# A change to a kernel

A Trainium2 kernel in raw Bass. Each change is traced through the code before it is run; then its result is given, and at the end why.

## The inputs

From the reference program:

~~~python
kernel_name = 'mk_prb_d1_jaxref_r8_15db8b'
_drawn_inputs = setup_inputs
def setup_inputs(seed: int=0):
    np.random.seed(seed)
    _w = jnp.asarray
    def _L0_attn_setup():
        import jax, jax.numpy as jnp
        import numpy as np
        B, S, D, H = (4, 256, 128, 16)
        DK = D // H
        def apply_rope(x, pos, inv_freq):
            sincos = pos[:, :, None].astype(jnp.float32) * inv_freq
            sin = jnp.repeat(jnp.sin(sincos), 2, axis=-1)[:, None]
            cos = jnp.repeat(jnp.cos(sincos), 2, axis=-1)[:, None]
            x_rot = jnp.stack([-x[..., 1::2], x[..., ::2]], axis=-1).reshape(x.shape)
            return x * cos + x_rot * sin
        key = jax.random.key(seed)
        ks = jax.random.split(key, 5)
        scale = 1.0 / np.sqrt(D)
        x = jax.random.normal(ks[0], (B, S, D), dtype=jnp.float32)
        W_q = jax.random.normal(ks[1], (D, D), dtype=jnp.float32) * scale
        W_k = jax.random.normal(ks[2], (D, D), dtype=jnp.float32) * scale
        W_v = jax.random.normal(ks[3], (D, D), dtype=jnp.float32) * scale
        W_o = jax.random.normal(ks[4], (D, D), dtype=jnp.float32) * scale
        return {'x': x, 'W_q': W_q, 'W_k': W_k, 'W_v': W_v, 'W_o': W_o}
    _L0_attn_in = _L0_attn_setup()
    def _L0_ffn_setup():
        import jax, jax.numpy as jnp
        import numpy as np
        E, K, D, F = (8, 2, 128, 512)
        EPS = 1e-06
        B, S = (2, 128)
        key = jax.random.key(seed)
        ks = jax.random.split(key, 6)
        s_in = 1.0 / np.sqrt(D)
        s_mid = 1.0 / np.sqrt(F)
        return {'x': jax.random.normal(ks[0], (B, S, D), dtype=jnp.float32), 'Wg': jax.random.normal(ks[1], (D, E), dtype=jnp.float32) * s_in, 'gamma': jnp.ones((E, D), dtype=jnp.float32), 'beta': jnp.zeros((E, D), dtype=jnp.float32), 'W1': jax.random.normal(ks[2], (E, D, F), dtype=jnp.float32) * s_in, 'b1': jnp.zeros((E, F), dtype=jnp.float32), 'W2': jax.random.normal(ks[3], (E, F, D), dtype=jnp.float32) * s_mid, 'b2': jnp.zeros((E, D), dtype=jnp.float32)}
    _L0_ffn_in = _L0_ffn_setup()
    _d = {'L0_attn_x': _L0_attn_in['x'], 'L0_attn_W_q': _L0_attn_in['W_q'], 'L0_attn_W_k': _L0_attn_in['W_k'], 'L0_attn_W_v': _L0_attn_in['W_v'], 'L0_attn_W_o': _L0_attn_in['W_o'], 'L0_ffn_Wg': _L0_ffn_in['Wg'], 'L0_ffn_gamma': _L0_ffn_in['gamma'], 'L0_ffn_beta': _L0_ffn_in['beta'], 'L0_ffn_W1': _L0_ffn_in['W1'], 'L0_ffn_b1': _L0_ffn_in['b1'], 'L0_ffn_W2': _L0_ffn_in['W2'], 'L0_ffn_b2': _L0_ffn_in['b2']}
    _x0 = _d['L0_attn_x']
    _d['L0_attn_x'] = jax.random.normal(jax.random.fold_in(jax.random.key(seed), 1), (4, 1024, 128), dtype=_x0.dtype)
    del _x0
    return _d
def setup_inputs(seed=0):
    import zlib
    import numpy as np
    out = dict(_drawn_inputs(seed))
    spreads = {'L0_ffn_gamma': (1.0, 0.2),
     'L0_ffn_beta': (0.0, 0.316),
     'L0_ffn_b1': (0.0, 0.319),
     'L0_ffn_b2': (0.0, 0.1)}
    factors = {}
    for name, (base, spread) in spreads.items():
        noise = np.random.default_rng([zlib.crc32(name.encode()), seed]).standard_normal(out[name].shape)
        drawn = base * np.exp(spread * noise) if base else spread * noise
        out[name] = jnp.asarray(drawn.astype(out[name].dtype))
    for name, factor in factors.items():
        out[name] = (out[name] * factor).astype(out[name].dtype)
    return out
~~~

## The kernel

This version passes the check below. Parts that the changes do not touch are left out, as marked.

~~~python
import math
from contextlib import ExitStack
import numpy as np
import concourse.bass as bass
from concourse import mybir
F32 = mybir.dt.float32
F32R = mybir.dt.float32r
BF16 = mybir.dt.bfloat16
I32 = mybir.dt.int32
U32 = mybir.dt.uint32
ALU = mybir.AluOpType
ACT = mybir.ActivationFunctionType
AX = mybir.AxisListType
P = 128
B, S, D = 4, 1024, 128
H, DK = 16, 8
E, F = 8, 512
T = B * S // P
TB = S // P
CH = 512
KB = S // P
FC = F // P
VW = DK + 1
QUADS = H // 4 * B
PER_QUAD = 2 * KB
PER_BATCH = 4 * PER_QUAD
STEPS = B * PER_BATCH
UNITS = 4
COPIES = 4
HIGH_BITS = -4096
ROPE_ORDER = ((0, 0), (0, 1), (1, 1), (1, 0))
SLOT_TILES = 71
TILE_BUFFERS = 4
SCATTER_LAG = TILE_BUFFERS + 2
NAME_FROM = 5
FIRST_ROW = 2 * TB * NAME_FROM
GROUP = 8
GROUPS = 2 * T // GROUP
W_LEN = F + F + FC + 2 + D
W2_AT, B1_AT, GA_AT, BE_AT, B2_AT = F, 2 * F, 2 * F + FC, 2 * F + FC + 1, 2 * F + FC + 2
LATE_E = 4
SCALE = 1.0 / math.sqrt(DK)
SAFE = 60.0
SWAPPED = [i ^ 1 for i in range(32)]
WO_AT, COLUMNS_AT = 3, 5
TURN_AT = {6: (1, 0), 7: (1, 1), 9: (2, 0), 11: (2, 1), 13: (3, 0), 15: (3, 1)}
VALUES_AT = {7 + k: (1 + k // 4, k % 4) for k in range(4 * (B - 1))}
TOP_AT = {4: 0, 11: 1, 15: 2, 19: 3}
XH_AT = 18
ROUTE_AT, RANKS_AT, PLACE_AT, SLOTS_AT = 20, 21, 23, 24
MARK_AT = {27 + 2 * g: g for g in range(GROUPS)}
INVERT_AT = {30 + 2 * g: g for g in range(GROUPS)}
TOKENS_AT = 46
PLAIN_AT = {46 + 2 * r: (1, r) for r in range(4)}
PLAIN_AT.update({PER_BATCH * b + 37 + 4 * r: (b + 1, r) for b in range(1, B - 1) for r in range(4)})
SPLIT_AT = {n + 1: piece for n, piece in PLAIN_AT.items()}
SQUARE_AT = {n + 3: piece for n, piece in PLAIN_AT.items()}
PROJECT_AT = {PER_BATCH * (b + 1) + 3 + 2 * h: (b, h) for b in range(B - 1) for h in range(2)}
PROJECT_AT[STEPS - 4] = (B - 1, 0)
LONG_IN = range(36, 62)
FFN_FROM = 54
FREE_STEPS = [n for n in range(FFN_FROM, STEPS) if n not in PLAIN_AT and n not in PROJECT_AT]
TWO_STEPS = (((0, FC), None), (None, (0, FC)))
THREE_STEPS = (((0, 3), None), ((3, FC), (0, 2)), (None, (2, FC)))
FIRST, SECOND, WEIGHTS_AT = {}, {}, {}
used = 0
for t in range(SLOT_TILES):
    n = FREE_STEPS[used]
    wide = n > PER_BATCH and n % PER_BATCH in LONG_IN and FREE_STEPS[used + 1] == n + 1
    for one, two in THREE_STEPS if wide else TWO_STEPS:
        if one:
            FIRST[FREE_STEPS[used]] = (t, *one)
        if two and t > 0:
            SECOND[FREE_STEPS[used]] = (t - 1, *two)
        used += 1
    if t + 2 < SLOT_TILES:
        WEIGHTS_AT[FREE_STEPS[used - 1]] = t + 2
SECOND[FREE_STEPS[used]] = (SLOT_TILES - 1, 0, FC)
LEAVES_BANK = [n for n in SECOND if n not in FIRST and n % KB]
NORM_AT = {min(n for n in LEAVES_BANK if n >= max(m for m in SQUARE_AT if SQUARE_AT[m][0] == b) + 1): b
           for b in range(1, B)}
FLAG_AT = {min(m for m in LEAVES_BANK if m >= n + 2): b for n, b in NORM_AT.items()}
BRANCH_AT = 61
LOAD_AT = max(SECOND) + 2
MERGE_AT = {LOAD_AT + 4 + 3 * b: b for b in range(B)}
def bank_uses():
    count, use = [0, 0], {}
    def take(k, *piece):
        count[k] += 1
        use[piece] = count[k]
    take(0, "turn", 0, 0)
    take(1, "turn", 0, 1)
    take(0, "norm", 0)
    take(0, "bound", 0)
    for n in range(STEPS):
        if n == WO_AT:
            take(0, "wo")
        if n == COLUMNS_AT:
            take(1, "rows")
        if n in TURN_AT:
            take(0, "turn", *TURN_AT[n])
        if n in VALUES_AT:
            take(1, "values", *VALUES_AT[n])
        if n == RANKS_AT:
            take(1, "ranks")
        if n == min(INVERT_AT):
            take(1, "tokens")
        if n in PLAIN_AT:
            take(0, "plain", *PLAIN_AT[n])
        if n in NORM_AT:
            take(0, "norm", NORM_AT[n])
        if n in FLAG_AT:
            take(0, "bound", FLAG_AT[n])
        if n in PROJECT_AT:
            take(0, "out", *PROJECT_AT[n])
        if n == FFN_FROM - 1:
            take(1, "tile", 0)
        if n in FIRST:
            t, c0, c1 = FIRST[n]
            if c0 == 0:
                if t + 1 < SLOT_TILES:
                    take(1, "tile", t + 1)
                take(0, "one", t)
        if n in SECOND:
            t, c0, c1 = SECOND[n]
            if c0 == 0:
                take(1, "two", t)
    take(0, "out", B - 1, 1)
    return use
USE = bank_uses()
def build(nc, x_d, wq_d, wk_d, wv_d, wo_d, wg_d, gamma_d, beta_d, w1_d, b1_d, w2_d, b2_d, cos_d, sin_d, const_d,
          out_d):
    ctx = ExitStack()
    with ctx:
        def sb(name, shape, dt=F32):
            return ctx.enter_context(nc.sbuf_tensor(name, shape, dt))
        def sem(name):
            return ctx.enter_context(nc.semaphore(name))
        xh_d = nc.dram_tensor("normed", [T * P, D], F32, kind="Internal").ap()
        y_d = nc.dram_tensor("token_out", [FIRST_ROW + 2 * T * P, D], F32, kind="Internal").ap()
        x = sb("x", [P, T, D])
        xn = sb("xn", [P, T, D])
        xnT = sb("xnT", [P, T * P])
        v9 = sb("v9", [P, B, KB, H, VW])
        ring = sb("ring", [P, UNITS, 2, CH])
        hl = sb("hl", [P, 2, 2, S])
        stack = [[sb(f"{s}{k}", [P, S]) for s in ("qs", "ks")] for k in range(2)]
        w_all = sb("w_all", [P, E, W_LEN])
        w_flat = w_all[:, :, :].rearrange("p e w -> p (e w)")
        xn_flat = xn[:, :, :].rearrange("p t d -> p (t d)")
        y_in = [home[:, k * 2 * TB * D:(k + 1) * 2 * TB * D] for home in (xn_flat, w_flat) for k in range(2)]
        marks = xn_flat.bitcast(BF16)
        place_mark = [marks[:, k * GROUP * P:(k + 1) * GROUP * P].rearrange("p (i c) -> p i c", i=GROUP)
                      for k in range(2)]
        tile_mark = marks[:, 2 * GROUP * P:2 * GROUP * P + GROUP * SLOT_TILES].rearrange("p (i c) -> p i c", i=GROUP)
        named_at = 3 * GROUP * P
        named = [marks[:, named_at + k * 2 * GROUP * SLOT_TILES:named_at + (k + 1) * 2 * GROUP * SLOT_TILES]
                 .rearrange("p (i v c) -> p i v c", i=GROUP, v=2) for k in range(2)]
        w_tile = [xn_flat[:, k * W_LEN:(k + 1) * W_LEN] for k in range(3)]
        work = sb("work", [P, 18 * P])
        xt = [work[:, k * P:(k + 1) * P] for k in range(TILE_BUFFERS)]
        ys = [work[:, (TILE_BUFFERS + k) * P:(TILE_BUFFERS + k + 1) * P] for k in range(TILE_BUFFERS)]
        xsT = [work[:, k * P:(k + 1) * P] for k in (8, 9)]
        hT = [work[:, (10 + FC * k) * P:(10 + FC * (k + 1)) * P].rearrange("p (c n) -> p c n", c=FC) for k in range(2)]
        cnt = work[:, 0:4 * T * E].rearrange("p (a t e) -> p a t e", a=4, e=E)
# ... lines 166 to 171 left out
        ident, before = const[:, 0:P], const[:, P:2 * P]
# ... lines 173 to 213 left out
        norm_b = sb("norm_b", [1, 3, H])
        flag_f = sb("flag_f", [1, B + 1])
        flag = sb("flag", [1, B], I32)
        shift = sb("shift", [P, S])
        mx = sb("mx", [P, 4 * TB])
        mrow = sb("mrow", [4 * TB, 3, P])
        sc = [ctx.enter_context(nc.psum_tensor(f"sc{k}", [P, 2 * CH], F32)) for k in range(2)]
        acc = [ctx.enter_context(nc.psum_tensor(f"acc{k}", [P, CH], F32)) for k in range(2)]
        bank = [ctx.enter_context(nc.psum_tensor(f"bank{k}", [P, CH], F32)) for k in range(2)]
# ... lines 223 to 240 left out
        gap_ok, gate_exp, pick_ok, slot_ok, owner_ok = (sem(n) for n in ("gap_ok", "gate_exp", "pick_ok", "slot_ok",
                                                                         "owner_ok"))
        base_ok, w_ok, merged, out_ok = (sem(n) for n in ("base_ok", "w_ok", "merged", "out_ok"))
        y_home = [sem(f"y_home{b}") for b in range(B)]
        xt_in = [sem(f"xt_in{k}") for k in range(TILE_BUFFERS)]
# ... lines 246 to 249 left out
        def wait(eng, s, value):
            if value > 0:
                eng.wait_ge(s, value)
        def body_steps(b):
            return range(PER_BATCH * b - 1, PER_BATCH * (b + 1) - 1)
        @block.sync
        def _(sp):
# ... lines 257 to 263 left out
            def load_stack(q, cols, landed):
                g = q % 4
                for s in range(2):
                    for c in range(COPIES):
                        part = c // 2 if s == 0 else c % 2
                        sp.dma_start(stack[q % 2][s][c:P:COPIES, cols], hl[32 * g:32 * g + 32, s, part, cols]
                                     ).then_inc(landed, 16)
# ... lines 271 to 283 left out
            def load_outputs():
                sp.wait_ge(w_ok, SLOT_TILES)
                for k in range(TILE_BUFFERS):
                    sp.wait_ge(y_out[k], 16 * len(range(k, SLOT_TILES, TILE_BUFFERS)))
                for b in range(B):
                    at = FIRST_ROW + 2 * S * b
                    sp.dma_start(y_in[b], y_d[at:at + 2 * S, :].rearrange("(p c) d -> p (c d)", p=P)
                                 ).then_inc(y_home[b], 16)
            def store_max(q):
                b = q // 4
                sp.wait_ge(m_split[b], q % 4 + 1)
                for j in range(4):
                    for i in range(2):
                        sp.dma_start(shift[32 * j + i:32 * j + i + 1, :].rearrange("o (q c) -> o q c", c=P),
                                     mrow[TB * j:TB * (j + 1), 1 + i, :]).then_inc(m_in[b], 16)
            for b in range(B):
                sp.wait_ge(flag_ok, b + 1)
                fast = sp.value_load(flag[0:1, b:b + 1], min_val=0, max_val=1)
                for n in body_steps(b):
                    q, step = (n + 1) // PER_QUAD, (n + 1) % PER_QUAD
                    if step == 0:
                        with sp.If(fast == 0):
                            store_max(q)
                    if step == (2 if (q + 1) % 4 else 8) and 1 <= q < QUADS - 1:
                        sp.wait_ge(low_ok, 4 * ((q + 1) // 4 + 1))
                        sp.wait_ge(s_mm, 2 * PER_QUAD * q)
# ... lines 310 to 317 left out
            for b in range(B):
                sp.wait_ge(merged, b + 1)
                for h in range(2):
                    t = TB * b + 4 * h
# ... lines 322 to 326 left out
        def _(pool):
# ... lines 328 to 343 left out
            for t in range(T):
                if t % 4 == 0:
                    b, h = t // TB, t // 4 % 2
                    pool.wait_ge(bank_taken[1 if t == 4 else 0], USE["turn", b, h])
                nc.gpsimd.tensor_scalar(xn[:, t, :], xn[:, t, :], small[:, 7, t:t + 1], None, ALU.mult
                                        ).then_inc(xh_ok, 1)
# ... lines 350 to 371 left out
        def _(pe):
            def enter_bank(k, *piece):
                wait(pe, bank_taken[k], USE[piece] - 1)
# ... lines 375 to 381 left out
            def turn(b, h):
                if b == 0:
                    pe.wait_ge((xn_dve, xn_act)[h], 4)
                else:
                    pe.wait_ge(xn_pool, TB * (b - 1) + 4 * (h + 1))
                k = h if b == 0 else 0
                enter_bank(k, "turn", b, h)
                for u in range(4):
                    last = nc.tensor.transpose(bank[k][:, u * P:(u + 1) * P], xn[:, TB * b + 4 * h + u, :], ident)
                last.then_inc(bank_full[k], 1)
            def xnT_is_there(b, h):
                pe.wait_ge(bank_taken[1 if (b, h) == (0, 1) else 0], USE["turn", b, h])
            def values_of(dst, b, m):
                for u in range(2):
                    t = TB * b + 2 * m + u
                    last = nc.tensor.matmul(dst[:, u * (D + E):(u + 1) * (D + E)], xnT[:, t * P:(t + 1) * P],
                                            wvg[:, :], start=True, stop=True)
                return last
            def values(b, m):
                xnT_is_there(b, m // 2)
                enter_bank(1, "values", b, m)
                values_of(bank[1], b, m).then_inc(bank_full[1], 1)
            def project_qk(dst, b, c, k):
                return nc.tensor.matmul(dst, wT[:, k, :], xnT[:, b * S + c * CH:b * S + (c + 1) * CH], start=True,
                                        stop=True)
            def plain(b, r):
                c, s = ROPE_ORDER[r]
                enter_bank(0, "plain", b, r)
                project_qk(bank[0][:, :], b, c, 2 * s).then_inc(bank_full[0], 1)
            def head_norms(b):
                enter_bank(0, "norm", b)
                pe.wait_ge(sq_ok, 4 * b + 4)
                for r in range(4):
                    c, s = ROPE_ORDER[r]
                    j = 32 * (2 * s + c)
                    last = nc.tensor.matmul(bank[0][j:j + 32, :], head_of[:, :], square[b][r], start=True, stop=True)
                last.then_inc(bank_full[0], 1)
            def check_bound(b):
                enter_bank(0, "bound", b)
                nc.tensor.transpose(bank[0][0:1, 0:P], norms[:, :], ident).then_inc(bank_full[0], 1)
# ... lines 422 to 474 left out
            def weigh(n):
                qh, kb = n // KB, n % KB
                b, g = qh // 8, qh // 2 % 4
                if kb == 0:
                    wait(pe, acc_out, qh - 1)
                pe.wait_ge(e_ok, 2 * n + 2)
                for j in range(4):
                    last = nc.tensor.matmul(acc[qh % 2][32 * j:32 * j + VW, :], v9[:, b, kb, 4 * g + j, :],
                                            ring[:, (2 * n + j // 2) % UNITS, j % 2, :],
                                            start=(kb == 0), stop=(kb == KB - 1))
                last.then_inc(pv_mm, 1)
            def turn_wo():
                pe.wait_ge(wo_sorted, 1)
                enter_bank(0, "wo")
                nc.tensor.transpose(bank[0][:, 0:D], wo_by_head[:, :], ident).then_inc(bank_full[0], 1)
            def turn_rows():
                pe.wait_ge(rows_in, 48)
                enter_bank(1, "rows")
                nc.tensor.transpose(bank[1][:, 0:48], rows[0:48, :], ident[0:48, 0:48]).then_inc(bank_full[1], 1)
            def ranks():
                pe.wait_ge(pick_ok, 1)
                enter_bank(1, "ranks")
                nc.tensor.matmul(bank[1][:, 0:T * E], before, cnt[:, 0, :, :], start=True, stop=True)
                nc.tensor.matmul(bank[1][:, T * E:2 * T * E], ones[:, :], cnt[:, 0, :, :], start=True, stop=True
                                 ).then_inc(bank_full[1], 1)
            def invert(g):
                pe.wait_ge(mark_ok, g + 1)
                if g == 0:
                    enter_bank(1, "tokens")
                for i in range(GROUP):
                    last = nc.tensor.matmul(bank[1][:, 0:2 * SLOT_TILES], place_mark[g % 2][:, i, :],
                                            named[g % 2][:, i, :, :].rearrange("p v c -> p (v c)"),
                                            start=(g == 0 and i == 0), stop=(g == GROUPS - 1 and i == GROUP - 1))
                last.then_inc(mark_mm if g < GROUPS - 1 else bank_full[1], 1)
            def tile_in(t):
                pe.wait_ge(xt_in[t % TILE_BUFFERS], 16 * (t // TILE_BUFFERS + 1))
                enter_bank(1, "tile", t)
                nc.tensor.transpose(bank[1][:, 0:P], xt[t % TILE_BUFFERS], ident).then_inc(bank_full[1], 1)
            def layer_one(t, c0, c1):
                if c0 == 0:
                    pe.wait_ge(w_ok, t + 1)
                    pe.wait_ge(bank_taken[1], USE["tile", t])
                    enter_bank(0, "one", t)
                for c in range(c0, c1):
                    last = nc.tensor.matmul(bank[0][:, c * P:(c + 1) * P], w_tile[t % 3][:, c * P:(c + 1) * P],
                                            xsT[t % 2], start=True, stop=True)
                if c1 == FC:
                    last.then_inc(bank_full[0], 1)
            def layer_two(t, c0, c1):
                if c0 == 0:
                    pe.wait_ge(bank_taken[0], USE["one", t])
                    enter_bank(1, "two", t)
                for c in range(c0, c1):
                    last = nc.tensor.matmul(bank[1][:, 0:D], hT[t % 2][:, c, :],
                                            w_tile[t % 3][:, W2_AT + c * D:W2_AT + (c + 1) * D],
                                            start=(c == 0), stop=(c == FC - 1))
                if c1 == FC:
                    last.then_inc(bank_full[1], 1)
            def project_out(b, h):
                pe.wait_ge(oT_ok, 2 * b + h + 1)
                enter_bank(0, "out", b, h)
                for i in range(4):
                    last = nc.tensor.matmul(bank[0][:, i * D:(i + 1) * D],
                                            oT[:, h * CH + i * P:h * CH + (i + 1) * P], woT[:, :], start=True,
                                            stop=True)
                last.then_inc(bank_full[0], 1)
# ... lines 541 to 599 left out
            def flag_of(b):
                pe.wait_ge(flag_ok, b + 1)
                return pe.value_load(flag[0:1, b:b + 1], min_val=0, max_val=1)
            def batches(b, fast):
                with pe.If(fast == 1):
                    following = attend(b, False)
                    if b + 1 < B:
                        batches(b + 1, following)
                with pe.Else():
                    for later in range(b, B):
                        attend(later, True)
# ... lines 611 to 614 left out
        def _(act):
# ... lines 616 to 618 left out
            act.dma_start(cos[:, :], cos_d).then_inc(rope_in, 16)
            act.dma_start(sin[:, :], sin_d).then_inc(rope_in, 16)
            act.wait_ge(const_in, 16)
            nc.scalar.activation(small[:, 1, 0:1], ident[:, 0:1], ACT.Exp).then_inc(table_in, 1)
            act.wait_ge(wqk_tr, 1)
            ps = acc[0][:, 0:2 * D].rearrange("p (k d) -> p k d", k=2)
            for s in range(2):
                nc.scalar.copy(wT[:, 2 * s, :], ps[:, s, :]).then_inc(wT_ok, 1)
                two = ps[:, s, :].rearrange("p (i r) -> p i r", r=2)
                rot = wT[:, 2 * s + 1, :].rearrange("p (i r) -> p i r", r=2)
                nc.scalar.copy(rot[:, :, 0], two[:, :, 1]).then_inc(wT_ok, 1)
                nc.scalar.copy(rot[:, :, 1], two[:, :, 0]).then_inc(wT_ok, 1)
            act.wait_ge(wv_tr, 1)
            nc.scalar.copy(wvg[:, 0:D], acc[1][:, 0:D]).then_inc(wvg_ok, 1)
            act.wait_ge(ln_ok, 1)
            for t in range(4, TB):
                nc.scalar.activation(xn[:, t, :], x[:, t, :], ACT.Identity, scale=small[:, 6, t:t + 1],
                                     bias=small[:, 8, t:t + 1]).then_inc(xn_act, 1)
            act.wait_ge(bank_full[1], USE["turn", 0, 1])
            nc.scalar.copy(xnT[:, CH:2 * CH], bank[1][:, :]).then_inc(bank_taken[1], 1)
            for r in range(4):
                act.wait_ge(proj, r + 1)
                nc.scalar.activation(square[0][r], sc[r % 2][:, 0:CH], ACT.Square).then_inc(sq_ok, 1)
            for m in range(4):
                act.wait_ge(v_mm, m + 1)
                src = acc[m % 2][:, 0:2 * (D + E)].rearrange("p (t c) -> p t c", t=2)
                nc.scalar.copy(v9[:, 0, 2 * m:2 * m + 2, :, 0:DK],
                               src[:, :, 0:D].rearrange("p t (h d) -> p t h d", h=H)).then_inc(v_act, 1)
                nc.scalar.copy(score[:, 2 * m:2 * m + 2, :], src[:, :, D:D + E]).then_inc(v_act, 1)
            act.wait_ge(table_in, 1)
            for n in range(STEPS):
                for u in range(2):
                    act.wait_ge(s_mm, 2 * n + u + 1)
                    nc.scalar.activation(ring[:, (2 * n + u) % UNITS, :, :],
                                         sc[u][:, :].rearrange("p (h c) -> p h c", h=2),
                                         ACT.Exp, scale=SCALE).then_inc(e_ok, 1)
                if n in SQUARE_AT:
                    b, r = SQUARE_AT[n]
                    act.wait_ge(sum_ok, 4 * (b - 1) + r + 1)
                    nc.scalar.activation(square[b][r], turned[r % 2][:, :], ACT.Square).then_inc(sq_ok, 1)
                if n == RANKS_AT:
                    act.wait_ge(gap_ok, 1)
                    nc.scalar.activation(small[:, 1, :], small[:, 0, :], ACT.Exp).then_inc(gate_exp, 1)
        @block.vector
        def _(v):
            chain = [0]
            def link(ins):
                chain[0] += 1
                ins.then_inc(dve, 1)
                v.wait_ge(dve, chain[0])
            def bank_is_full(k, *piece):
                v.wait_ge(bank_full[k], USE[piece])
            nc.vector.memset(ones[:, :], 1.0).then_inc(ones_ok, 1)
            v.wait_ge(const_in, 16)
            nc.vector.tensor_copy(head_of[:, :], head_row).then_inc(head_ok, 1)
            def rsqrt(src, dst, ts, done=None):
                val, tmp, half = small[:, src, ts], small[:, 10, ts], small[:, 12, ts]
                y = small[:, dst, ts]
                nc.vector.tensor_scalar(half, val, -0.5, None, ALU.mult)
                link(nc.vector.tensor_scalar(tmp.bitcast(I32), val.bitcast(I32), 1, None, ALU.arith_shift_right))
                link(nc.vector.tensor_scalar(y.bitcast(I32), tmp.bitcast(I32), -1.0, float(0x5f3759df), ALU.mult,
                                             ALU.add))
                for k in range(3):
                    link(nc.vector.tensor_tensor(tmp, y, y, ALU.mult))
                    link(nc.vector.tensor_tensor(tmp, tmp, half, ALU.mult))
                    last = nc.vector.scalar_tensor_tensor(out=y, in0=tmp, scalar=1.5, in1=y, op0=ALU.add, op1=ALU.mult)
                    if k == 2 and done is not None:
                        last.then_inc(done, 1)
                    else:
                        link(last)
            def moments(b):
                v.wait_ge(x_in[b], 16)
                for t in range(TB * b, TB * (b + 1)):
                    last = nc.vector.bn_stats(stats[:, t, :], x[:, t, :])
                link(last)
                for t in range(TB * b, TB * (b + 1)):
                    last = nc.vector.bn_aggr(mv[:, t, :], stats[:, t, :])
                link(last)
            def factors(ts):
                link(nc.vector.tensor_scalar(small[:, 9, ts], mv[:, ts, 1], 1e-5, None, ALU.add))
                rsqrt(9, 6, ts)
                nc.vector.scalar_tensor_tensor(out=small[:, 8, ts], in0=mv[:, ts, 0], scalar=-1.0,
                                               in1=small[:, 6, ts], op0=ALU.mult, op1=ALU.mult).then_inc(ln_ok, 1)
            def split_high(r):
                c, s = ROPE_ORDER[r]
                at = slice(c * CH, (c + 1) * CH)
                return nc.vector.tensor_scalar(hl[:, s, 0, at].bitcast(I32), turned[r % 2][:, :].bitcast(I32),
                                               HIGH_BITS, None, ALU.bitwise_and)
            def bound(b):
                bank_is_full(0, "norm", b)
                nc.vector.reduce_max(norms[:, :], bank[0][:, :], AX.X).then_inc(bank_taken[0], 1)
            def decide(b):
                bank_is_full(0, "bound", b)
                of_rows = bank[0][0:1, 0:P].rearrange("o (s c h) -> o s c h", s=2, c=2)
                for k in range(2):
                    last = nc.vector.reduce_max(norm_b[:, k, :], of_rows[:, k, :, 0:H].rearrange("o c h -> o h c"), AX.X)
                last.then_inc(bank_taken[0], 1)
                v.wait_ge(bank_taken[0], USE["bound", b])
                link(nc.vector.tensor_tensor(norm_b[:, 2, :], norm_b[:, 0, :], norm_b[:, 1, :], ALU.mult))
                link(nc.vector.reduce_max(flag_f[:, B:B + 1], norm_b[:, 2, :], AX.X))
                if b == 0:
                    link(nc.vector.tensor_scalar(flag_f[:, 0:1], flag_f[:, B:B + 1], (SAFE / SCALE) ** 2, None,
                                                 ALU.is_le))
                else:
                    link(nc.vector.scalar_tensor_tensor(out=flag_f[:, b:b + 1], in0=flag_f[:, B:B + 1],
                                                        scalar=(SAFE / SCALE) ** 2, in1=flag_f[:, b - 1:b],
                                                        op0=ALU.is_le, op1=ALU.mult))
                nc.vector.tensor_copy(flag[:, b:b + 1], flag_f[:, b:b + 1]).then_inc(flag_ok, 1)
            moments(0)
            factors(slice(0, TB))
            v.wait_ge(ln_ok, 1)
            for t in range(4):
                nc.vector.tensor_scalar(xn[:, t, :], x[:, t, :], small[:, 6, t:t + 1], small[:, 8, t:t + 1],
                                        ALU.mult, ALU.add).then_inc(xn_dve, 1)
            bank_is_full(0, "turn", 0, 0)
            nc.vector.tensor_copy(xnT[:, 0:CH], bank[0][:, :]).then_inc(bank_taken[0], 1)
            v.wait_ge(rope_in, 32)
            for r in range(4):
                c, s = ROPE_ORDER[r]
                at = slice(c * CH, (c + 1) * CH)
                v.wait_ge(proj, r + 1)
                wait(v, low_ok, r - 1)
                nc.vector.tensor_tensor(rotated[:, :], sc[r % 2][:, CH:2 * CH], sin[:, at], ALU.mult)
                v.wait_ge(sq_ok, r + 1)
                nc.vector.tensor_tensor(turned[r % 2][:, :], sc[r % 2][:, 0:CH], cos[:, at], ALU.mult
                                        ).then_inc(rope_out, 1)
                v.wait_ge(rope_out, r + 1)
                link(nc.vector.tensor_tensor(turned[r % 2][:, :], turned[r % 2][:, :], rotated[:, :], ALU.add))
                split_high(r).then_inc(high_ok, 1)
                if r == 2:
                    bound(0)
            decide(0)
            v.wait_ge(v_act, 8)
            for k in range(2):
                nc.vector.memset(acc[k][:, :], 0.0).then_inc(acc_clear, 1)
            for b in range(1, B):
                moments(b)
            factors(slice(TB, T))
            rstd = small[:, 6, :]
            v.wait_ge(ln_ok, 2)
            link(nc.vector.tensor_tensor(small[:, 5, :], mv[:, :, 1], rstd, ALU.mult))
            link(nc.vector.tensor_tensor(small[:, 5, :], small[:, 5, :], rstd, ALU.mult))
            link(nc.vector.tensor_scalar(small[:, 5, :], small[:, 5, :], 1e-6, None, ALU.add))
            rsqrt(5, 7, slice(0, T), xh_scale)
            def maxima(q):
                b, base = q // 4, q % 4
                for n in range(4 * TB):
                    v.wait_ge(m_mm[b], 4 * TB * base + n + 1)
                    nc.vector.reduce_max(mx[:, n:n + 1], sc[n % 2][:, :], AX.X).then_inc(m_red[b], 1)
                v.wait_ge(m_tr[b], base + 1)
                wait(v, m_in[b], 16 * 8 * base)
                nc.vector.tensor_scalar(mrow[:, 0, :], sc[0][0:4 * TB, 0:P], -1.0, None, ALU.mult
                                        ).then_inc(m_chain[b], 1)
                v.wait_ge(m_chain[b], 2 * base + 1)
                nc.vector.tensor_scalar(mrow[:, 1, :].bitcast(I32), mrow[:, 0, :].bitcast(I32), HIGH_BITS, None,
                                        ALU.bitwise_and).then_inc(m_chain[b], 1)
                v.wait_ge(m_chain[b], 2 * base + 2)
                nc.vector.tensor_tensor(mrow[:, 2, :], mrow[:, 0, :], mrow[:, 1, :], ALU.subtract
                                        ).then_inc(m_split[b], 1)
            def tail(qh):
                g, half = qh // 2 % 4, qh % 2
                v.wait_ge(pv_mm, KB * (qh + 1))
                nc.vector.transpose(blocks[:, :, :].rearrange("p q r -> p (q r)"), acc[qh % 2][:, :]
                                    ).then_inc(acc_out, 1)
                v.wait_ge(acc_out, qh + 1)
                link(nc.vector.reciprocal(rec[:, :], blocks[:, :, DK]))
                link(nc.vector.tensor_tensor(att[:, half, :, DK * g:DK * (g + 1)], blocks[:, :, 0:DK],
                                             rec[:, :].unsqueeze(2).to_broadcast([P, H, DK]), ALU.mult))
                if g == 3:
                    nc.vector.transpose(oT[:, half * CH:(half + 1) * CH],
                                        att[:, half, :, :].rearrange("p q r -> p (q r)")).then_inc(oT_ok, 1)
            def take_wo():
                bank_is_full(0, "wo")
                nc.vector.tensor_copy(woT[:, :], bank[0][:, 0:D]).then_inc(bank_taken[0], 1)
            def take_rows():
                bank_is_full(1, "rows")
                nc.vector.tensor_copy(w_all[:, :, B1_AT:B1_AT + FC],
                                      bank[1][:, 0:32].rearrange("p (e c) -> p e c", e=E))
                nc.vector.tensor_copy(w_all[:, :, GA_AT], bank[1][:, 32:40])
                nc.vector.tensor_copy(w_all[:, :, BE_AT], bank[1][:, 40:48]).then_inc(bank_taken[1], 1)
            def take_turned(b, h):
                bank_is_full(0, "turn", b, h)
                at = b * S + h * CH
                nc.vector.tensor_copy(xnT[:, at:at + CH], bank[0][:, :]).then_inc(bank_taken[0], 1)
            def take_values(b, m):
                t = TB * b + 2 * m
                bank_is_full(1, "values", b, m)
                src = bank[1][:, 0:2 * (D + E)].rearrange("p (t c) -> p t c", t=2)
                nc.vector.tensor_copy(v9[:, b, 2 * m:2 * m + 2, :, 0:DK],
                                      src[:, :, 0:D].rearrange("p t (h d) -> p t h d", h=H)).then_inc(v_ok, 1)
                nc.vector.tensor_copy(score[:, t:t + 2, :], src[:, :, D:D + E]).then_inc(bank_taken[1], 1)
            def tops(b):
                if b > 0:
                    v.wait_ge(bank_taken[1], USE["values", b, 3])
                for t in range(TB * b, TB * (b + 1)):
                    last = nc.vector.max(top[:, t, :], score[:, t, :])
                link(last)
                for t in range(TB * b, TB * (b + 1)):
                    last = nc.vector.max_index(topi[:, t, :], top[:, t, :], score[:, t, :])
                link(last)
            def route():
                nc.vector.tensor_tensor(small[:, 0, :], top[:, :, 1], top[:, :, 0], ALU.subtract).then_inc(gap_ok, 1)
                link(nc.vector.tensor_copy(topf[:, :, :], topi[:, :, 0:2]))
                for k in range(2):
                    link(nc.vector.tensor_tensor(pick[:, k, :, :], iota_e.unsqueeze(1).to_broadcast([P, T, E]),
                                                 topf[:, :, k:k + 1].to_broadcast([P, T, E]), ALU.is_equal))
                nc.vector.tensor_tensor(cnt[:, 0, :, :], pick[:, 0, :, :], pick[:, 1, :, :], ALU.add
                                        ).then_inc(pick_ok, 1)
            def take_ranks():
                bank_is_full(1, "ranks")
                nc.vector.tensor_copy(rank[:, :, :, :], bank[1][:, :].rearrange("p (a t e) -> p a t e", a=2, e=E)
                                      ).then_inc(bank_taken[1], 1)
            def gates():
                v.wait_ge(gate_exp, 1)
                e, w1, w2, ws = small[:, 1, :], small[:, 2, :], small[:, 3, :], small[:, 4, :]
                link(nc.vector.tensor_scalar(w2, e, 1.0, None, ALU.add))
                link(nc.vector.reciprocal(w1, w2))
                link(nc.vector.tensor_tensor(w2, e, w1, ALU.mult))
                link(nc.vector.tensor_tensor(ws, w1, w2, ALU.add))
                link(nc.vector.tensor_tensor(small[:, 11, :], ws, small[:, 6, :], ALU.mult))
                nc.vector.tensor_tensor(small[:, 14, :], ws, small[:, 8, :], ALU.mult)
                nc.vector.tensor_scalar(small[:, 13, :], small[:, 11, :], 1.0, None, ALU.add).then_inc(ws_ok, 1)
            def place():
                v.wait_ge(bank_taken[1], USE["ranks",])
                link(nc.vector.tensor_copy(cnt[:, 1, :, :], rank[:, 1, :, :]))
                a, far = 1, 1
                while far < T:
                    nxt = 3 - a
                    nc.vector.tensor_copy(cnt[:, nxt, 0:far, :], cnt[:, a, 0:far, :])
                    link(nc.vector.tensor_tensor(cnt[:, nxt, far:T, :], cnt[:, a, far:T, :],
                                                 cnt[:, a, 0:T - far, :], ALU.add))
                    a, far = nxt, 2 * far
                incl = cnt[:, a, :, :]
                total = incl[:, T - 1, :]
                link(nc.vector.tensor_scalar(exp_s[:, 0, :], total, float(P - 1), None, ALU.add))
                link(nc.vector.tensor_copy(exp_i[:, 0, :], exp_s[:, 0, :]))
                link(nc.vector.tensor_scalar(exp_i[:, 1, :], exp_i[:, 0, :], 7, None, ALU.arith_shift_right))
                link(nc.vector.tensor_copy(exp_s[:, 0, :], exp_i[:, 1, :]))
                link(nc.vector.tensor_copy(exp_s[:, 1, :], exp_s[:, 0, :]))
                a2, far = 1, 1
                while far < E:
                    nxt = 3 - a2
                    nc.vector.tensor_copy(exp_s[:, nxt, 0:far], exp_s[:, a2, 0:far])
                    link(nc.vector.tensor_tensor(exp_s[:, nxt, far:E], exp_s[:, a2, far:E],
                                                 exp_s[:, a2, 0:E - far], ALU.add))
                    a2, far = nxt, 2 * far
                ends = exp_s[:, a2, :]
                link(nc.vector.tensor_tensor(exp_s[:, 3, :], ends, exp_s[:, 0, :], ALU.subtract))
                link(nc.vector.tensor_scalar(exp_s[:, 3, :], exp_s[:, 3, :], float(P), None, ALU.mult))
                pos = cnt[:, 3, :, :]
                link(nc.vector.tensor_tensor(pos, incl, rank[:, 1, :, :], ALU.subtract))
                link(nc.vector.tensor_tensor(pos, pos, rank[:, 0, :, :], ALU.add))
                link(nc.vector.tensor_tensor(pos, pos, exp_s[:, 3:4, :].to_broadcast([P, T, E]), ALU.add))
                for k in range(2):
                    link(nc.vector.tensor_tensor(cnt[:, 0, :, :], pos, pick[:, k, :, :], ALU.mult))
                    link(nc.vector.reduce_sum(slot_f[:, k, :], cnt[:, 0, :, :], AX.X))
                    nc.vector.tensor_copy(slot[:, k, :], slot_f[:, k, :]).then_inc(slot_ok, 1)
                own_cmp = cnt[0:1, :, :, :].rearrange("p a t e -> p (a t) e")[:, 0:SLOT_TILES + 2, :]
                link(nc.vector.tensor_tensor(own_cmp,
                                             iota_t[0:1, :].unsqueeze(2).to_broadcast([1, SLOT_TILES + 2, E]),
                                             exp_s[0:1, a2:a2 + 1, :].to_broadcast([1, SLOT_TILES + 2, E]), ALU.is_ge))
                link(nc.vector.reduce_sum(owner_f[:, 0, :], own_cmp, AX.X))
                link(nc.vector.tensor_scalar(owner_f[:, 1, :], owner_f[:, 0, :], float(E - 1), None, ALU.min))
                nc.vector.tensor_copy(owner[:, :], owner_f[:, 1, :]).then_inc(owner_ok, 1)
            def halves_of_slots():
                v.wait_ge(slot_ok, 2)
                both = slot[:, :, :].rearrange("p k t -> p (k t)").bitcast(I32)
                nc.vector.tensor_scalar(slot_i[:, 0, :], both, 7, None, ALU.arith_shift_right)
                link(nc.vector.tensor_scalar(slot_i[:, 1, :], both, P - 1, None, ALU.bitwise_and))
                link(nc.vector.tensor_copy(slot_hl[:, :, :], slot_i[:, :, :]))
            def mark(g):
                if g == 0:
                    v.wait_ge(xh_out, 16 * B)
                wait(v, mark_mm, g - 1)
                wait(v, mark_ok, g)
                k, js = g % 2, slice(GROUP * g, GROUP * (g + 1))
                shape = [P, GROUP, SLOT_TILES]
                nc.vector.tensor_tensor(place_mark[k], iota_p.unsqueeze(1).to_broadcast([P, GROUP, P]),
                                        slot_hl[:, 1, js].unsqueeze(2).to_broadcast([P, GROUP, P]), ALU.is_equal)
                link(nc.vector.tensor_tensor(tile_mark, iota_t[:, 0:SLOT_TILES].unsqueeze(1).to_broadcast(shape),
                                             slot_hl[:, 0, js].unsqueeze(2).to_broadcast(shape), ALU.is_equal))
                nc.vector.tensor_scalar(named[k][:, :, 0, :], tile_mark, row_name, None, ALU.mult)
                nc.vector.tensor_tensor(named[k][:, :, 1, :], tile_mark,
                                        pick_name[:, js].unsqueeze(2).to_broadcast(shape), ALU.mult
                                        ).then_inc(mark_ok, 1)
            def tokens():
                bank_is_full(1, "tokens")
                nc.vector.tensor_copy(names[:, :, :], bank[1][:, 0:2 * SLOT_TILES].rearrange("p (v c) -> p v c", v=2)
                                      ).then_inc(bank_taken[1], 1)
                v.wait_ge(bank_taken[1], USE["tokens",])
                row, pair = names[:, 0, :], names[:, 1, :]
                nc.vector.scalar_tensor_tensor(out=unused[:, 0, :], in0=row, scalar=0.0, in1=iota_t[:, 0:SLOT_TILES],
                                               op0=ALU.is_equal, op1=ALU.mult)
                link(nc.vector.tensor_copy(name_i[:, 0, :], pair))
                nc.vector.tensor_tensor(unused[:, 1, :], unused[:, 0, :], pair, ALU.add)
                nc.vector.tensor_scalar(name_i[:, 1, :], name_i[:, 0, :], 4, None, ALU.arith_shift_right)
                link(nc.vector.tensor_scalar(name_i[:, 0, :], name_i[:, 0, :], 1, None, ALU.arith_shift_right))
                link(nc.vector.tensor_copy(half_f[:, :, :], name_i[:, :, :]))
                nc.vector.scalar_tensor_tensor(out=half_f[:, 0, :], in0=half_f[:, 0, :], scalar=float(P), in1=row,
                                               op0=ALU.mult, op1=ALU.add)
                link(nc.vector.scalar_tensor_tensor(out=half_f[:, 1, :], in0=half_f[:, 1, :],
                                                    scalar=float(2 * S - 2 * TB), in1=unused[:, 1, :], op0=ALU.mult, op1=ALU.add))
                nc.vector.tensor_scalar(token[:, 0, :], half_f[:, 0, :], -float(NAME_FROM), 0.0, ALU.add,
                                        ALU.max)
                nc.vector.scalar_tensor_tensor(out=token[:, 1, :], in0=row, scalar=float(2 * TB), in1=half_f[:, 1, :],
                                               op0=ALU.mult, op1=ALU.add).then_inc(token_ok, 1)
            def take_plain(b, r):
                c = ROPE_ORDER[r][0]
                at = slice(c * CH, (c + 1) * CH)
                bank_is_full(0, "plain", b, r)
                nc.vector.tensor_tensor(turned[r % 2][:, :], bank[0][:, :], cos[:, at], ALU.mult)
                nc.vector.stream_shuffle(rotated[:, :], bank[0][:, :], SWAPPED).then_inc(bank_taken[0], 1)
            def split(b, r):
                c, s = ROPE_ORDER[r]
                at = slice(c * CH, (c + 1) * CH)
                v.wait_ge(bank_taken[0], USE["plain", b, r])
                link(nc.vector.tensor_tensor(rotated[:, :], rotated[:, :], sin[:, at], ALU.mult))
                nc.vector.tensor_tensor(turned[r % 2][:, :], turned[r % 2][:, :], rotated[:, :], ALU.add
                                        ).then_inc(sum_ok, 1)
                v.wait_ge(sum_ok, 4 * (b - 1) + r + 1)
                for k in range(2):
                    v.wait_ge(stack_in[k], 16 * 2 * COPIES * 2 * b)
                link(split_high(r))
                nc.vector.tensor_tensor(hl[:, s, 1, at], turned[r % 2][:, :], hl[:, s, 0, at], ALU.subtract
                                        ).then_inc(low_ok, 1)
            def add_out(b, h):
                t = TB * b + 4 * h
                bank_is_full(0, "out", b, h)
                v.wait_ge(base_ok, t + 4)
                nc.vector.tensor_tensor(x[:, t:t + 4, :], bank[0][:, :].rearrange("p (t d) -> p t d", t=4),
                                        x[:, t:t + 4, :], ALU.add).then_inc(bank_taken[0], 1)
            def weights(t):
                e = v.value_load(owner[0:1, t:t + 1], min_val=0, max_val=E - 1)
                if t >= 3:
                    v.wait_ge(bank_taken[1], USE["two", t - 3])
                nc.vector.tensor_copy(w_tile[t % 3], w_all[:, bass.ds(e, 1), :].rearrange("p o w -> p (o w)")
                                      ).then_inc(w_ok, 1)
            def columns(t):
                bank_is_full(1, "tile", t)
                v.wait_ge(w_ok, t + 1)
                nc.vector.tensor_scalar(xsT[t % 2], bank[1][:, 0:P], w_tile[t % 3][:, GA_AT:GA_AT + 1],
                                        w_tile[t % 3][:, BE_AT:BE_AT + 1], ALU.mult, ALU.add
                                        ).then_inc(bank_taken[1], 1)
            def relu(t):
                bank_is_full(0, "one", t)
                for c in range(FC):
                    last = nc.vector.tensor_scalar(hT[t % 2][:, c, :], bank[0][:, c * P:(c + 1) * P],
                                                   w_tile[t % 3][:, B1_AT + c:B1_AT + c + 1], 0.0, ALU.add, ALU.max)
                last.then_inc(bank_taken[0], 1)
            def rows_out(t):
                bank_is_full(1, "two", t)
                wait(v, y_out[t % TILE_BUFFERS], 16 * (t // TILE_BUFFERS))
                nc.vector.tensor_tensor(ys[t % TILE_BUFFERS], bank[1][:, 0:D], w_tile[t % 3][:, B2_AT:B2_AT + D], ALU.add
                                        ).then_inc(bank_taken[1], 1)
            def merge(b):
                v.wait_ge(y_home[b], 16)
                v.wait_ge(base_ok, TB * (b + 1))
                y = y_in[b].rearrange("p (t k d) -> p t k d", t=TB, k=2)
                for k in range(2):
                    for u in range(TB):
                        t = TB * b + u
                        last = nc.vector.scalar_tensor_tensor(out=x[:, t, :], in0=y[:, u, k, :],
                                                              scalar=small[:, 2 + k, t:t + 1], in1=x[:, t, :],
                                                              op0=ALU.mult, op1=ALU.add)
                    if k == 0:
                        link(last)
                last.then_inc(merged, 1)
            def aside(n):
                if n % KB == 0 and n > 0:
                    tail(n // KB - 1)
                if n == WO_AT:
                    take_wo()
                if n == COLUMNS_AT:
                    take_rows()
                if n in TURN_AT:
                    take_turned(*TURN_AT[n])
                if n in VALUES_AT:
                    take_values(*VALUES_AT[n])
                if n in TOP_AT:
                    tops(TOP_AT[n])
                if n == ROUTE_AT:
                    route()
                if n == RANKS_AT:
                    take_ranks()
                if n == PLACE_AT:
                    gates()
                if n == SLOTS_AT:
                    place()
                    halves_of_slots()
                if n in MARK_AT:
                    mark(MARK_AT[n])
                if n == TOKENS_AT:
                    tokens()
                if n in PLAIN_AT:
                    take_plain(*PLAIN_AT[n])
                if n in PROJECT_AT:
                    add_out(*PROJECT_AT[n])
                if n == FFN_FROM - 1:
                    v.wait_ge(exp_in, 16 * 3 * E)
                    v.wait_ge(owner_ok, 1)
                    weights(0)
                    columns(0)
                    weights(1)
                if n in FIRST:
                    t, c0, c1 = FIRST[n]
                    if c0 == 0 and t + 1 < SLOT_TILES:
                        columns(t + 1)
                    if c1 == FC:
                        relu(t)
                if n in SECOND:
                    t, c0, c1 = SECOND[n]
                    if c1 == FC:
                        rows_out(t)
                if n in WEIGHTS_AT:
                    weights(WEIGHTS_AT[n])
                if n in SPLIT_AT:
                    split(*SPLIT_AT[n])
                if n in NORM_AT:
                    bound(NORM_AT[n])
                if n in FLAG_AT:
                    decide(FLAG_AT[n])
                if n in MERGE_AT:
                    merge(MERGE_AT[n])
            for b in range(B):
                v.wait_ge(flag_ok, b + 1)
                fast = v.value_load(flag[0:1, b:b + 1], min_val=0, max_val=1)
                for n in body_steps(b):
                    if (n + 1) % PER_QUAD == 0:
                        with v.If(fast == 0):
                            maxima((n + 1) // PER_QUAD)
                    if n >= 0:
                        aside(n)
            tail(2 * QUADS - 1)
            add_out(B - 1, 1)
def positions():
    return np.arange(S).reshape(P, TB).T.reshape(S)
def rope_tables():
    inv_freq = (np.float32(1.0) / np.power(np.float32(10000.0), np.arange(0, DK, 2, dtype=np.float32)
                                           / np.float32(DK))).astype(np.float32)
    angle = positions().astype(np.float32)[None, :] * np.tile(np.repeat(inv_freq, 2), H)[:, None]
    sign = np.where(np.arange(P) % 2 == 0, np.float32(-1.0), np.float32(1.0))[:, None]
    return np.cos(angle).astype(np.float32), sign * np.sin(angle).astype(np.float32)
def constants():
    c = np.zeros((P, 5 * P + 2 * T), np.float32)
    i = np.arange(P)
    c[:, 0:P] = np.eye(P)
    c[:, P:2 * P] = i[:, None] < i[None, :]
    c[:, 2 * P:2 * P + H] = (i[:, None] // DK) == np.arange(H)[None, :]
    c[:, 3 * P:3 * P + E] = np.arange(E)
    c[:, 3 * P + E:3 * P + E + SLOT_TILES + 2] = np.arange(SLOT_TILES + 2)
    c[:, 4 * P - 1] = i + NAME_FROM
    c[:, 4 * P:5 * P] = i[None, :]
    c[:, 5 * P:5 * P + 2 * T] = (2 * np.arange(T)[None, :] + np.arange(2)[:, None]).reshape(1, 2 * T)
    return c
INPUTS = ["L0_attn_x", "L0_attn_W_q", "L0_attn_W_k", "L0_attn_W_v", "L0_attn_W_o", "L0_ffn_Wg", "L0_ffn_gamma",
          "L0_ffn_beta", "L0_ffn_W1", "L0_ffn_b1", "L0_ffn_W2", "L0_ffn_b2"]
def kernel(**inputs):
# ... lines 1076 to 1082 left out
    for name, a in given:
        arrays[name] = a
        args.append(nc.dram_tensor(name, a.shape, mybir.dt.from_np(a.dtype), kind="ExternalInput").ap())
    args.append(nc.dram_tensor("out", (B, S, D), F32, kind="ExternalOutput").ap())
# ... lines 1087 to 1089 left out
~~~

## The check

Each version is built for the chip and then run in the instruction-level simulator with its race detector on. The run must end, and the outputs must be finite and agree with the reference within bounds. A version can fail by a data race, a semaphore race, a deadlock, NaN or inf, wrong values, a read of memory that it has not written, or a refusal by the build. The simulator fills memory that was never written with NaN and refuses most reads of bytes that still belong to an earlier tile. The race detector takes semaphore waits and drains, with what follows from them, as order. Queue order serves between TensorE's matmuls and transposes, except in the row-tile case below; on another engine it does not order a compute instruction's write after an earlier compute instruction's read, whatever the distance. It also counts as data races, when nothing orders them, two engines on one PSUM bank and 32-partition quadrant, reads included; two matmuls from different row tiles of one tiling mode into one bank and quadrant; and two Pool instructions in which different Q7 cores both read or both write the same 16 partitions, the cores being counted from each operand's start partition. A wait on an engine's compute instruction covers its earlier compute instructions. Most reads of SBUF or PSUM bytes last written under another tensor's name are refused, padding included.

## Change 1, to the kernel above

~~~diff
--- before.py
+++ after.py
@@ -57,7 +57,7 @@
 SQUARE_AT = {n + 3: piece for n, piece in PLAIN_AT.items()}
 PROJECT_AT = {PER_BATCH * (b + 1) + 3 + 2 * h: (b, h) for b in range(B - 1) for h in range(2)}
 PROJECT_AT[STEPS - 4] = (B - 1, 0)
-LONG_IN = range(36, 62)
+LONG_IN = range(28, 62)
 FFN_FROM = 54
 FREE_STEPS = [n for n in range(FFN_FROM, STEPS) if n not in PLAIN_AT and n not in PROJECT_AT]
 TWO_STEPS = (((0, FC), None), (None, (0, FC)))
@@ -721,7 +721,7 @@
                                                  ALU.is_le))
                 else:
                     link(nc.vector.scalar_tensor_tensor(out=flag_f[:, b:b + 1], in0=flag_f[:, B:B + 1],
-                                                        scalar=(SAFE / SCALE) ** 2, in1=flag_f[:, b - 1:b],
+                                                        scalar=(0.0 if b == 3 else (SAFE / SCALE) ** 2), in1=flag_f[:, b - 1:b],
                                                         op0=ALU.is_le, op1=ALU.mult))
                 nc.vector.tensor_copy(flag[:, b:b + 1], flag_f[:, b:b + 1]).then_inc(flag_ok, 1)
             moments(0)
~~~

### Trace

1. Hunks in order.
   - `LONG_IN` starts at 28, not 36. It feeds `FIRST`, `SECOND`, `WEIGHTS_AT`, `LEAVES_BANK`, `NORM_AT`, `FLAG_AT`, `LOAD_AT`, `MERGE_AT` and `USE`.
   - `decide(3)` compares `flag_f[:, B:B + 1]` with 0.0, which touches `flag_f[:, 3]`, `flag[:, 3]` and the branches of batch 3.

2. Rebuild the schedule. `FREE_STEPS` holds 202 - 15 = 187 steps. Tiles t0 to t17 take two steps each, ending at 90, 91.
   - Step 92 is 28 mod 64, so t18 is now 92, 93, 94. Then come t19 at 95 to 97, t20 at 98 to 100, t21 at 102 to 104, t22 at 106 to 108, and so on to t27 at 123 to 125.
   - Middle: t42 takes 156 to 158, t51 takes 187 to 189, t52 takes 190, 191.
   - End: t65 takes 218, 219; t66 takes 220 to 222; t70 takes 232 to 234; the last `SECOND` is at 235.
   - The list does not run out.

3. Does a split accumulation meet another use of its bank? In the triple of t21, `layer_one` (0,3) is at 102, (3,4) at 103, and the `layer_two` pieces, of t20, are at 103 and 104. Plain projections fall at 101 and 105, outside. Every new triple is three consecutive steps. `USE` follows the same order, so bank 0 and bank 1 counts agree.

4. Are the flags in time? For b=2, the last square is at 116. The first leaving step from 117 on is 119, and the flag goes to 122. For b=3, the norm is at 183 and the flag at 186. The printed readers for those batches start at 127 and 191. `BRANCH_AT` = 61 suggests 125 and 189, but `attend` is left out. Both flags precede these.

5. `weights(t + 2)` overwrites `w_tile[(t - 1) % 3]` on the last step of t. `rows_out(t - 1)` stands before it and `v.wait_ge(bank_taken[1], USE["two", t - 3])` covers it. For t=70 no copy follows. That place is closed by this wait.

6. Second hunk: the bound is a positive product of norms, so `is_le` 0.0 gives 0 and batch 3 takes the maxima path. `maxima(12)` to `maxima(15)` run at 191, 207, 223, 239, using `sc`, `mx`, `mrow` and per-batch semaphores. `store_max` waits on `m_split[3]` 1 to 4, which those calls produce. `m_in[3]` rises 128 per quad, matching `16 * 8 * base`. The PE side is partly left out (attend, scores), so only the printed side is consistent. The immediate 0.0 is legal.

7. The tail of the schedule: `LOAD_AT` = 237, and merges fall at 241, 244, 247, 250. `aside` runs up to 254, so all four merges happen. No `merged` increment is lost.

8. What neighbours `merge(3)` at 250? In the earlier version t70 took 222, 223, with the last `SECOND` at 224, `LOAD_AT` 226 and `merge(3)` at 239. The tails at 240 and 248 then followed with their `link` waits. Now the tail at 248 comes before the merge, and `PROJECT_AT[252]` = (3, 0) comes two steps after it.

9. `merge(3)`, k=1, reads and writes `x[:, t, :]` for t = 24 to 31, and only its last instruction does `then_inc(merged, 1)`. Then `add_out(3, 0)` reads and writes `x[:, 24:28, :]`. Is anything between them a wait that covers the merge?
   - `bank_is_full(0, "out", 3, 0)`: the PE side waits on `oT_ok` 7, made by `tail(30)` at 248, before the merge. `enter_bank` needs the previous bank 0 take, `relu(70)` at 233. Neither covers 250.
   - `v.wait_ge(base_ok, 28)`: `merge(3)` itself already waited for 32, so this adds nothing.
   - PE's `acc_out` wait at 248 needs 30; `e_ok` comes from ACT, which on printed lines waits on no DVE work of step 250.
   - Step 251 has no aside work: not a multiple of 8, no tile work. Maxima next would be at 255, outside the loop.
   - The `link(last)` inside `merge` covers k=0 only. `merged` is waited on by SP alone.

10. So the k=1 reads of `x` tiles 24 to 27 precede the write of the same bytes by `add_out(3, 0)` with no wait. The check says that DVE queue order does not order such a write after a read at any distance. The read of the k=1 results is likewise unlinked; the Trainium skill's VectorE page warns that its DRAIN does not make a same-engine read-after-write safe. `add_out(3, 1)` follows `tail(31)` with its links, so it is covered.

11. Weighing: bank order, flags and the printed maxima path hold. The unlinked pair on `x` at steps 250 and 252 exists on every schedule, so the forecast is a data race report on `x`. Left is only the chance that an unseen PE wait at step 251 or 252 covers it.

Verdict before the run: it fails with a data race (chance of passing: 7 in 100).

### Result

The version failed with a data race.

~~~text
RaceCondition: Single-core race (core 0)
READ(x) without proper synchronization with prior op WRITE(x) which is DVE instruction #1226, but this READ is only synchronized with DVE instructions through #1225.
Prior Instruction I-28288 : DVE TensorScalarPtr wait:S[dve]>=207 out=[dt.float32@x_set+3072:[[4096, 128], [1, 128]]] in=[dt.float32@w_all_set+2176:[[9264, 128], [1, 128]], dt.float32@small_set+120:[[480, 128], [1, 1]], dt.float32@x_set+3072:[[4096, 128], [1, 128]]] op0=AluOpType.mult reverse0=False op1=AluOpType.add reverse1=False apply_transpose=False is_tensor_scalar_addr=False is_scalar_tensor_tensor=True is_tensor_tensor_scan=False negate_second_output=False 
Current Instruction I-28298 : DVE TensorTensor wait:S[base_ok]>=28 out=[dt.float32@x_set+3072:[[4096, 128], [1, 512]]] in=[dt.float32@bank0_set:[[512, 128], [1, 512]], dt.float32@x_set+3072:[[4096, 128], [1, 512]]] op=AluOpType.add  update:S[bank_taken0]++1
~~~

## Trying a fix

Steps 9 and 10 found this fault: the prior write at `x_set+3072`, instruction #1226, is tile 24 of `merge(3)` with k=1, and the unsynchronized read, ordered only through #1225, is `add_out(3, 0)`. A repair must let DVE wait for `merged` before that read.

~~~diff
--- before.py
+++ after.py
@@ -984,4 +984,5 @@
                         link(last)
                 last.then_inc(merged, 1)
+                v.wait_ge(merged, b + 1)
             def aside(n):
                 if n % KB == 0 and n > 0:
~~~

The wait on the last k=1 instruction covers all eight, so `add_out(3, 0)` at step 252 follows both reads and writes of tiles 24 to 27. Each merge raises `merged` once, in batch order, so `b + 1` is reachable and SP's counts stay unchanged. No other printed write of `x` by DVE lacks a wait before it. The remaining risk is a later fault in the left-out output stores or in batch 3's bounded path, which seems small. Chance of passing: 90 in 100.

The patched version passed the check.

The pass confirms that the wait on `merged` removes the reported race, and the patch keeps both hunks of the change; the patched version was not run on a chip. The try says that a repair must use `merged`; that is too strict, since a wait before the read on the increment of any DVE compute instruction at or after the last k = 1 instruction would order the pair. It cures the fault: DVE now waits for the k = 1 results. It makes DVE wait behind all four merges, though the shown pair needs the wait only after `merge(3)`; a wait for `merged` to reach 4 could stand in `add_out(3, 0)` instead, but not in the earlier calls of `add_out`, which come before any merge. Neither hunk was run alone.

## Why change 1 failed

By the check and its message, a DVE access needs a wait or a drain to be ordered after an earlier DVE write; DVE queue order is not enough. In the original kernel `merge(3)` ran at 239, and the `link` waits of the tails at 240 and 248 covered it.

The VectorE page also says that one intervening DVE op removed the measured stale read. Here at least four ops (tiles 28 to 31) intervene, so harm on a chip is unlikely; not run.

The trace in hindsight. The forecast was right. Step 9 decided it; step 10 named both the write-after-read and the unlinked read, and the message reports the latter. Step 11 is false where it says that the unlinked pair on `x` exists on every schedule: the tails that step 8 itself names cover it in the original schedule. The pair comes from the `LONG_IN` hunk. Steps 4 and 6 rested partly on the left-out `attend` and scores; the patched version keeps both hunks and passes, which bears out their conclusions for these inputs. The first result settles the doubt left in step 11: no unseen PE wait covers the pair.

To carry over. When a schedule constant moves work between steps, list the waits and drains that used to fall between two accesses of one buffer, at least one of them a write, on the same engine other than TensorE, and check that one still covers the last earlier access of the shared bytes.
